# A change to a kernel

A Trainium2 kernel in raw Bass. Each change is traced through the code before it is run; then its result is given, and at the end why.

## The inputs

From the reference program:

~~~python
kernel_name = 'mk_hybrid_d1_jaxref_r4_18c4ee'
~~~

The reference program's inputs, by name, type and shape:

~~~text
L0_attn_a_x: float32 [16, 512, 256]
L0_attn_a_Wq: float32 [256, 256]
L0_attn_a_Wk: float32 [256, 256]
L0_attn_a_Wv: float32 [256, 256]
L0_attn_a_Wo: float32 [256, 256]
L0_attn_b_Wq: float32 [256, 256]
L0_attn_b_bq: float32 [256]
L0_attn_b_Wk: float32 [256, 256]
L0_attn_b_bk: float32 [256]
L0_attn_b_Wv: float32 [256, 256]
L0_attn_b_bv: float32 [256]
L0_attn_b_Wf: float32 [16, 256]
L0_attn_b_bf: float32 [16]
L0_attn_b_Wo: float32 [256, 256]
L0_attn_b_bo: float32 [256]
L0_ffn_router_w: float32 [64, 256]
L0_ffn_w_gate: float32 [64, 256, 192]
L0_ffn_w_up: float32 [64, 256, 192]
L0_ffn_w_down: float32 [64, 192, 256]
L0_ffn_ws_gate_up: float32 [256, 384]
L0_ffn_ws_down: float32 [192, 256]
~~~

## The kernel

This version passes the check below. Parts that the changes do not touch are left out, as marked.

~~~python
import math
import numpy as np
def wait(eng, sem, value):
    if not isinstance(value, int) or value > 0:
        eng.wait_ge(sem, value)
def passed_by(eng, passed):
    eng.sem_inc(passed, 1)
def walk(eng, total, trip, look_back, stages):
    deepest = max(lag for lag, _ in stages)
    lead = trip * -(-(deepest + look_back) // trip)
    def step(s, k, peeled):
        for lag, stage in stages:
# ... lines 13 to 25 left out
MAX_SLOTS = 3
ROW = ((0, 16, 32, 48, 64, 80), (64, 80, 96, 0, 16, 32))
# ... lines 28 to 36 left out
def attention_project(nc, dram, x_in, wq, wk, wv, const, ahead):
# ... lines 38 to 42 left out
    P, D, H, DK = 128, 256, 16, 16
    TPB, TRIP = 4, 8
    S = TPB * P
    SEQS = 16
    TILES = SEQS * TPB
    HALF = DK // 2
    with ExitStack() as ctx:
        def sb(name, shape, dt=fp32):
            return ctx.enter_context(nc.sbuf_tensor("a1_" + name, shape, dt))
        def pb(name, shape, dt=fp32):
            return ctx.enter_context(nc.psum_tensor("a1_" + name, shape, dt))
        def sem(name):
            return nc.alloc_semaphore("a1_" + name)
# ... lines 56 to 58 left out
        ident = const["ident_sb"]
# ... lines 60 to 63 left out
        xt = sb("xt", [P, TRIP, D])
# ... lines 65 to 70 left out
        xnT = sb("xnT", [P, 2, 2, P])
# ... lines 72 to 81 left out
        const_in, w_turned, w_copied, setup = sem("const_in"), sem("w_turned"), sem("w_copied"), sem("setup")
        x_loaded = [sem(f"x_loaded{k}") for k in range(TRIP)]
        stats_done, mv_done, ve_done, rstd_done, xn_done = (sem(n) for n in ("stats_done", "mv_done", "ve_done", "rstd_done", "xn_done"))
        x_turned, xnT_done, qk_projected, v_projected, v_copied = (sem(n) for n in ("x_turned", "xnT_done", "qk_projected", "v_projected", "v_copied"))
# ... lines 86 to 124 left out
        def _(pool):
# ... lines 126 to 128 left out
            def inverse_deviation(n, k):
# ... lines 130 to 146 left out
        def _(dve):
# ... lines 148 to 153 left out
            def statistics(n, k):
# ... lines 155 to 189 left out
        def _(act):
            for held, source in ahead:
                act.dma_start(held, source).then_inc(ahead_loaded, 16)
            def normalise(n, k):
# ... lines 194 to 197 left out
            def evacuate_x(n, k):
# ... lines 199 to 255 left out
def attention_mix(nc, dram, x_in, x_out, const):
# ... lines 257 to 260 left out
    ALU, ACT, AX = mybir.AluOpType, mybir.ActivationFunctionType, mybir.AxisListType
    P, D, H, DK, S = 128, 256, 16, 16, 512
# ... lines 263 to 266 left out
    HALF = H // 2
    VW = 2 * DK
    SHIFT_ROW = (96, 48)
    K_ALL = (98, 112)
    L_TURN, L_S, L_MIX, L_OCOPY, L_OTURN = 1, 5, 7, 8, 10
    L_ATT, L_OUT, L_STORE = (10, 12), (11, 13), 14
    def turns_in_order(order, total):
        at, n = {}, 0
# ... lines 275 to 286 left out
    with ExitStack() as ctx:
        def sb(name, shape, dt=fp32):
            return ctx.enter_context(nc.sbuf_tensor("a2_" + name, shape, dt))
        def pb(name, shape, dt=fp32):
            return ctx.enter_context(nc.psum_tensor("a2_" + name, shape, dt))
        def sem(name):
            return nc.alloc_semaphore("a2_" + name)
        woT = sb("woT", [P, 2, D])
        fill = sb("fill", [P, 2])
        ident, wo_rows = const["ident_sb"], const["wo_rows"]
# ... lines 297 to 309 left out
        attT = sb("attT", [P, 2, 4, P])
# ... lines 311 to 367 left out
        def _(sp):
# ... lines 369 to 373 left out
            def load_m(seq, u, f):
                wait(sp, m_drained, m_turn("shift", seq.ahead(4 * f + 3 + L_TURN)) + 1)
                for r in range(2):
                    row, at = SHIFT_ROW[0] + r, r * 4
# ... lines 378 to 418 left out
        def _(pool):
# ... lines 420 to 446 left out
            def load_odd(n, step):
# ... lines 448 to 454 left out
                for r in range(2):
                    row, at = SHIFT_ROW[1] + r, HALF + r * 4
# ... lines 457 to 480 left out
        def _(pe):
# ... lines 482 to 485 left out
            def max_products(t):
                def stage(n, step):
# ... lines 488 to 492 left out
                    for e in range(2):
                        rows = slice(ROW[e][0], ROW[e][0] + MAX_SLOTS * DK)
# ... lines 495 to 548 left out
            def turn_att(q):
                def stage(n, step):
# ... lines 551 to 555 left out
                    for t in range(2):
                        for c in range(2):
                            at = (2 * t + c) * P
# ... lines 559 to 578 left out
        def _(dve):
# ... lines 580 to 593 left out
            def normalise(n, step):
# ... lines 595 to 619 left out
        def _(act):
# ... lines 621 to 638 left out
            def copy_output(n, step):
# ... lines 640 to 654 left out
def moe_front(nc, tag, dram, x_in, x_out, const):
# ... lines 656 to 658 left out
    ALU, ACT, AX = mybir.AluOpType, mybir.ActivationFunctionType, mybir.AxisListType
    P, D, T, E, SF, CAP = 128, 256, 8192, 64, 192, 128
    SR = SF - P
    TILES, TPR = T // P, 4
    ROUNDS, S = TILES // TPR, TPR * P
    XB, RB = 3, 4
    OWN, EARLY_BUFFERS, KEPT_BUFFERS = 4, 4, 4
    XT = 10
    MARK = -1e30
    GROUP = 4
    GROUPS = E // GROUP
    slots, slots_f = const["slots"], const["slots_f"]
    L_NORM, L_LOGITS, L_GATE = 1, 2, 3
    EARLY = ROUNDS // 2
# ... lines 673 to 676 left out
    STEPS = shared_at(ROUNDS - 1) + 3
    with ExitStack() as ctx:
        def sb(name, shape, dt=fp32):
            return ctx.enter_context(nc.sbuf_tensor(f"{tag}f_" + name, shape, dt))
        def pb(name, shape, dt=fp32):
            return ctx.enter_context(nc.psum_tensor(f"{tag}f_" + name, shape, dt))
        def sem(name):
            return nc.alloc_semaphore(f"{tag}f_" + name)
        w_gu, w_d = const["ws_gate_up_sb"], const["ws_down_sb"]
        ident, rw_rows, spare_row = const["ident_sb"], const["rw_rows"], const["spare_row_sb"]
# ... lines 687 to 695 left out
        early, at = const["early"], 0
# ... lines 697 to 733 left out
        setup, w_turned, w_copied, pad_stored = (sem(n) for n in ("setup", "w_turned", "w_copied", "pad_stored"))
# ... lines 735 to 754 left out
        def in_turn(stages):
            for s in range(STEPS):
                for at, stage, items in stages:
                    for i in range(items):
                        if at(i) == s:
                            stage(i)
        @block.sync
        def _(sp):
# ... lines 763 to 779 left out
            sp.wait_ge(setup, 3)
            sp.dma_start(dram["rows"][T:T + P, :], zeros[:]).then_inc(pad_stored, 16)
            def load_weights(i):
                if i == 0:
                    sp.wait_ge(xn_done, TPR)
# ... lines 785 to 805 left out
        def _(pool):
            nc.gpsimd.memset(minus_half[:], -0.5).then_inc(setup, 1)
            nc.gpsimd.memset(eps[:], 1e-5).then_inc(setup, 1)
            nc.gpsimd.memset(zeros[:], 0.0).then_inc(setup, 1)
            nc.gpsimd.memset(ones[:], 1.0).then_inc(setup, 1)
            nc.gpsimd.memset(chosen[:, :, 0:1], 0.0).then_inc(setup, 1)
            nc.gpsimd.memset(later_tiles[:, 0:E], 0.0).then_inc(setup, 1)
            nc.gpsimd.memset(later_tiles[:, E:2 * E], 1.0).then_inc(setup, 1)
            pool.wait_ge(setup, 7)
            nc.gpsimd.memset(hT[SR:P, :, 1, :], 0.0).then_inc(setup, 1)
            pool.wait_ge(setup, 8)
            nc.gpsimd.memset(w_d[SR:P, 1, :], 0.0).then_inc(setup, 1)
            pool.wait_ge(setup, 9)
            def inverse_deviation(s):
                pool.wait_ge(mv_done, TPR * (s + 1))
                nc.gpsimd.tensor_tensor(var_eps[:, s % 2], mean_var[:, s % 2, :, 1:2], eps[:].rearrange("p (t o) -> p t o", o=1).to_broadcast([P, TPR, 1]),
                                        ALU.add).then_inc(ve_done, 1)
                pool.wait_ge(ve_done, s + 1)
                wait(pool, xn_done, TPR * (s - 1))
                nc.gpsimd.tensor_tensor(rstd[:, s % 2], var_eps[:, s % 2], minus_half[:].rearrange("p (t o) -> p t o", o=1).to_broadcast([P, TPR, 1]),
                                        ALU.pow).then_inc(rstd_done, 1)
            def gates(s):
                pool.wait_ge(recip_done, s + 1)
                wait(pool, row_stored[s % RB], 16 * (s // RB))
                nc.gpsimd.tensor_tensor(row[:, s % RB, :, D:], picked[:, s % 2], total[:, s % 2].to_broadcast([P, TPR, E]), ALU.mult).then_inc(gate_done, 1)
            def add(r):
                pool.wait_ge(xr_loaded[r % 2], 16 * (r // 2 + 1))
                for q in range(2):
                    half = xo[:, r % 2, 2 * q:2 * q + 2, :]
                    pool.wait_ge(down_copied, 2 * r + q + 1)
                    nc.gpsimd.tensor_tensor(half, half, xr[:, r % 2, 2 * q:2 * q + 2, :], ALU.add).then_inc(added, 1)
            in_turn([(lambda i: i, inverse_deviation, ROUNDS), (lambda i: i + L_GATE, gates, ROUNDS), (lambda r: shared_at(r) + 1, add, ROUNDS)])
        @block.vector
        def _(dve):
# ... lines 840 to 846 left out
            def statistics(s):
# ... lines 848 to 853 left out
            def aggregate(s):
                wait(dve, rstd_done, s - 1)
                wait(dve, xn_done, TPR * (s - 1))
# ... lines 857 to 859 left out
            def normalise(s):
# ... lines 861 to 863 left out
                for t in range(TPR):
                    nc.vector.tensor_scalar(row[:, s % RB, t, 0:D], x_of(s)[:, t, :], mean_var[:, s % 2, t, 0:1], rstd[:, s % 2, t],
                                            ALU.subtract, ALU.mult).then_inc(xn_done, 1)
# ... lines 867 to 874 left out
            def shift(s):
                wait(dve, exp_done, s - 1)
                nc.vector.tensor_tensor(logit[:, s % 2], ps_l[:, 0:TPR * E].rearrange("p (t e) -> p t e", e=E),
                                        top8[:, s % 2, :, 0:1].to_broadcast([P, TPR, E]), ALU.subtract).then_inc(logit_done, 1)
# ... lines 879 to 881 left out
            def pick(s):
# ... lines 883 to 886 left out
                nc.vector.tensor_reduce(total[:, s % 2], picked[:, s % 2], AX.X, ALU.add).then_inc(total_done, 1)
# ... lines 888 to 896 left out
            def reach(k):
# ... lines 898 to 902 left out
                nc.vector.tensor_tensor(reached[:, heads, :], along[0:E, :].rearrange("p (o s) -> p o s", o=1).to_broadcast([E, GROUP, CAP]),
                                        tiles_before[:, heads].rearrange("p (e o) -> p e o", o=1).to_broadcast([E, GROUP, CAP]), ALU.is_ge).then_inc(reached_done, 1)
# ... lines 905 to 919 left out
            nc.vector.scalar_tensor_tensor(number[:], ps_x[:, 0, 0:E], float(P), count[:], ALU.mult, ALU.add).then_inc(number_done, 1)
# ... lines 921 to 923 left out
            for out in (slots, slots_f):
                nc.vector.scalar_tensor_tensor(out[:], number[:], float(-P), empty[:], ALU.add, ALU.add).then_inc(slots_done, 1)
            dve.wait_ge(slots_done, 2)
        @block.scalar
        def _(act):
            def keep(q):
                def stage(s):
                    act.wait_ge(x_was_turned, 2 * s + q + 1)
                    wait(act, gated, 3 * (s - XT + 1))
                    nc.scalar.activation(x_turned[:, kept_at(s), :, 2 * q * P:2 * (q + 1) * P], ps_x[:], ACT.Copy).then_inc(x_kept, 1)
# ... lines 934 to 944 left out
            def copy_down(r):
# ... lines 946 to 949 left out
                for q in range(2):
                    act.wait_ge(down_done, 2 * r + q + 1)
                    nc.scalar.activation(xo[:, r % 2, 2 * q:2 * q + 2, :], ps_d[q][:], ACT.Copy).then_inc(down_copied, 1)
            def copy_rise(k):
                act.wait_ge(rise_ready, k + 1)
                wait(act, place_ready, k - 1)
                nc.scalar.activation(rise[:, k % 2], ps_x[0:E].rearrange("p c t -> p (c t)"), ACT.Copy).then_inc(rise_done, 1)
# ... lines 957 to 959 left out
        def _(pe):
# ... lines 961 to 963 left out
            nc.tensor.matmul(ps_l[:, 0:P], spare_row[:].to_broadcast([P, P]), ident[:], start=True, stop=True).then_inc(w_turned, 1)
            pe.wait_ge(w_copied, 4)
            pe.wait_ge(setup, 9)
            def turn_x(q):
                def stage(s):
                    pe.wait_ge(xn_done, TPR * s + 2 * q + 2)
# ... lines 970 to 1000 left out
            def down(q):
                def stage(r):
                    pe.wait_ge(h_done, 2 * (r + 1))
                    wait(pe, down_copied, 2 * (r - 1) + q + 1)
                    for t in range(2):
                        at = (2 * q + t) * P
# ... lines 1007 to 1028 left out
            def count_reached(k):
                pe.wait_ge(rise_done, GROUPS)
                pe.wait_ge(reached_done, GROUPS)
# ... lines 1032 to 1037 left out
            in_turn([(lambda i: i + L_LOGITS, logits, ROUNDS), (lambda i: i + L_NORM, turn_x(0), ROUNDS), (even, climb, GROUPS),
                     (down_at, down(0), ROUNDS), (shared_at, gate_up(0), ROUNDS), (lambda i: i + L_NORM, turn_x(1), ROUNDS), (even, find_place, GROUPS),
                     (odd, climb, GROUPS), (down_at, down(1), ROUNDS), (shared_at, gate_up(1), ROUNDS), (odd, find_place, GROUPS),
                     (shared_at, gate_up(2), ROUNDS), (lambda i: i + L_GATE, count_tiles, ROUNDS), (lambda i: STEPS - 1, count_reached, 1)])
def pair_of_weights(const, i, k):
    two = slice(2 * i, 2 * i + 2)
# ... lines 1044 to 1047 left out
def moe_experts(nc, tag, dram, x_out, const):
    import concourse.bass as bass
    from concourse import mybir
    from contextlib import ExitStack
    fp32, u32 = mybir.dt.float32, mybir.dt.uint32
    ALU, ACT, AX = mybir.AluOpType, mybir.ActivationFunctionType, mybir.AxisListType
# ... lines 1054 to 1060 stand in the diff
    with ExitStack() as ctx:
        def sb(name, shape, dt=fp32):
            return ctx.enter_context(nc.sbuf_tensor(f"{tag}e_" + name, shape, dt))
        def pb(name, shape, dt=fp32):
            return ctx.enter_context(nc.psum_tensor(f"{tag}e_" + name, shape, dt))
        def sem(name):
            return nc.alloc_semaphore(f"{tag}e_" + name)
        ident, spare_row = const["ident_sb"], const["spare_row_sb"]
# ... lines 1069 to 1092 left out
         hT_done, y1_ready, y1_done, y0_ready, y0_done) = (sem(n) for n in (
             "rows_done", "aside_done", "spread_0", "same_done", "left_done", "same_next_done", "slots_1_done", "x_turned", "xT_done", "h_ready",
             "silu_done", "h_done", "h_turned", "hT_done", "y1_ready", "y1_done", "y0_ready", "y0_done"))
        (masks_done, w_turned, w_copied) = (sem(n) for n in ("masks_done", "w_turned", "w_copied"))
        prepares = tag == "m1"
# ... lines 1098 to 1106 stand in the diff
                for lag, stage in stages:
                    if 0 <= s - lag < PAIRS:
                        stage(s - lag)
        @block.sync
        def _(sp):
# ... lines 1112 to 1118 left out
        def _(pool):
            def gather(j):
                def stage(i):
# ... lines 1122 to 1124 left out
                    pool.indirect_dma_start(xg[:, k, j, :], None, dram["rows"][:, :],
                                            bass.IndirectOffsetOnAxis(slots[:, 2 * i + j:2 * i + j + 1], 0)).then_inc(gathered[k], 16)
                return stage
            def scatter_first(i):
# ... lines 1129 to 1133 left out
                pool.indirect_dma_start(x_out[:, :], bass.IndirectOffsetOnAxis(slots[:, 2 * i:2 * i + 1], 0), y[:, i % YB, 0, :], None,
                                        compute_op=ALU.add).then_inc(scattered[0], 16)
            def scatter_second(i):
# ... lines 1137 to 1139 left out
                pool.indirect_dma_start(x_out[:, :], bass.IndirectOffsetOnAxis(slots_1[:, i:i + 1], 0), y[:, i % YB, 1, :], None,
                                        compute_op=ALU.add).then_inc(scattered[1], 16)
# ... lines 1142 to 1145 left out
        def _(pe):
            def spread_first(i):
                wait(pe, same_done, i)
                wait(pe, same_next_done, i - 1)
                nc.tensor.matmul(ps_r[:], slots_f[:, 2 * i:2 * i + 1].to_broadcast([P, P]), ident[:], start=True, stop=True).then_inc(spread_0, 1)
# ... lines 1151 to 1207 left out
        def _(act):
            def copy_x(i):
                act.wait_ge(x_turned, i + 1)
                wait(act, h_ready, 2 * (i - 1))
                nc.scalar.activation(xgT[:, i % 2], ps_x[:], ACT.Copy).then_inc(xT_done, 1)
# ... lines 1213 to 1218 left out
            def copy_h(i):
                act.wait_ge(h_turned, i + 1)
                wait(act, y0_ready, i - 1)
                nc.scalar.activation(hT[:, i % 2], ps_t[0:FH], ACT.Copy).then_inc(hT_done, 1)
            def copy_second(i):
                act.wait_ge(y1_ready, i + 1)
                wait(act, scattered[1], 16 * (i - YB + 1))
                nc.scalar.activation(y[:, i % YB, 1, :], ps_y[i % 2][:, 1, :], ACT.Copy).then_inc(y1_done, 1)
            in_turn([(L_DOWN, copy_second), (L_TURN, copy_x), (L_GU, silu(0)), (L_GU, silu(1)), (L_TURN_H, copy_h)])
            def keep_b_weights(i):
                act.wait_ge(w_turned, i + 1)
                bank = (ps_x, ps_t)[i % 2]
                if i < 3:
                    nc.scalar.activation(b_w[i][:].rearrange("p (c a) -> p c a", c=2), bank[:].rearrange("p c r a -> p c (r a)"), ACT.Copy).then_inc(w_copied, 1)
                elif i == 3:
                    nc.scalar.activation(b_w[3][:].rearrange("p (c a) -> p c a", c=2)[:, :, 0:D], bank[:].rearrange("p c r a -> p c (r a)"),
                                         ACT.Copy).then_inc(w_copied, 1)
# ... lines 1236 to 1244 left out
        def _(dve):
            nc.vector.tensor_scalar(last_rows[:], spare_row[:], float(T), None, ALU.add).then_inc(rows_done, 1)
            dve.wait_ge(rows_done, 1)
            nc.vector.tensor_scalar(aside[:], slots_f[:], -1.0, last_rows[:], ALU.mult, ALU.add).then_inc(aside_done, 1)
# ... lines 1249 to 1259 left out
            def set_aside(i):
                dve.wait_ge(same_done, i + 1)
                nc.vector.scalar_tensor_tensor(left[:, i:i + 1], aside[:, 2 * i + 1:2 * i + 2], repeated[:, i:i + 1], slots_f[:, 2 * i + 1:2 * i + 2],
                                               ALU.mult, ALU.add).then_inc(left_done, 1)
# ... lines 1264 to 1277 left out
                                                   ALU.mult, ALU.mult).then_inc(h_done, 1)
                return stage
            def copy_first(i):
                dve.wait_ge(y0_ready, i + 1)
                wait(dve, scattered[0], 16 * (i - YB + 1))
# ... lines 1283 to 1314 stand in the diff
    from contextlib import ExitStack
    fp32, bf16 = mybir.dt.float32, mybir.dt.bfloat16
    ALU, ACT, AX = mybir.AluOpType, mybir.ActivationFunctionType, mybir.AxisListType
    P, D, H, DK, B = 128, 256, 16, 16, 8
    STEPS, COLS, GROUPS = 16, 8, 64
    SG = 4
    VB = 12
    VW = 2 * DK
    VF = D + H
# ... lines 1324 to 1330 stand in the diff
        def sb(name, shape, dt=fp32):
            return ctx.enter_context(nc.sbuf_tensor("b_" + name, shape, dt))
        def pb(name, shape, dt=fp32):
            return ctx.enter_context(nc.psum_tensor("b_" + name, shape, dt))
        def sem(name):
            return nc.alloc_semaphore("b_" + name)
        xo = sb("xo", [P, B, D])
        w_q, w_k, w_o, w_vf = (const["b_w_" + m][:].rearrange("p (c a) -> p c a", c=2) for m in "qkov")
        w_qk = (w_q, w_k)
        ident = const["ident_sb"]
        later = const["later_sb"]
        upto = const["upto_sb"]
        own = const["own_sb"]
# ... lines 1344 to 1350 stand in the diff
        var_eps = sb("var_eps", [P, 2, 1])
        rstd = sb("rstd", [P, 4, 1])
        xn = sb("xn", [P, 4, D])
        xnT = sb("xnT", [P, 2, 2, SG * P])
        e_qk = sb("e_qk", [P, 2, PAIR, SG * P])
        r_qk = sb("r_qk", [P, 2, SG * P])
        q_bd = sb("q_bd", [P, 2, HALVES, SG, PAIR, P])
        kT = sb("kT", [P, 2, HALVES, SG * P])
        v_aug = sb("v_aug", [P, VB, H, VW])
        z_f = sb("z_f", [P, 2, SG, H])
        low_f = sb("low_f", [P, 2, SG, H])
        abs_f = sb("abs_f", [P, 2, SG, H])
        log_f = sb("log_f", [P, 2, SG, H])
        log_upto = sb("log_upto", [P, 2, H, STEPS])
        decay = sb("decay", [P, 3, H, STEPS])
        spread = sb("spread", [P, 2, H, STEPS, COLS])
        weight = sb("weight", [P, 2, H, P])
        o_sb = sb("o_sb", [P, 2, 4 * P])
        den = sb("den", [P, 2, H])
        att = sb("att", [P, 2, D])
        attT = sb("attT", [P, 2, 2, P])
        ps_p = pb("ps_p", [P, SG * P])
        ps_a = pb("ps_a", [P, SG * P])
# ... lines 1374 to 1380 stand in the diff
         low_done, abs_done, f_exp_done, f_log_done, log_done, upto_done, sums_ready, decay_done, spread_done, s_ready, weight_done,
         o_ready, o_copied, o_turned, den_done, att_done, att_turned, attT_done, out_ready, added) = (sem(n) for n in (
             "stats_done", "mv_done", "ve_done", "rstd_done", "xn_done", "x_turned", "xnT_done", "vf_ready", "v_copied", "f_copied",
             "p_ready", "r_done", "e_done", "phi_done", "low_done", "abs_done", "f_exp_done", "f_log_done", "log_done", "upto_done", "sums_ready",
             "decay_done", "spread_done", "s_ready", "weight_done", "o_ready", "o_copied", "o_turned", "den_done", "att_done",
             "att_turned", "attT_done", "out_ready", "added"))
        block = ctx.enter_context(nc.Block(no_gpsimd_drain=True))
        def group_rows(t, n):
            return t.rearrange("(s c) d -> s c d", s=STEPS)[:, bass.ds(n * COLS, COLS), :]
        def all_but_last(stage):
            return lambda n: stage(n) if n < GROUPS - 1 else None
        def only_last(stage):
            return lambda n: stage(n) if n == GROUPS - 1 else None
        def out_bank(n):
            return ps_w if n < GROUPS - 1 else ps_p[:].rearrange("p (i a) -> p i a", a=P)
        def in_turn(stages):
            for s in range(GROUPS + max(lag for lag, _ in stages)):
                for lag, stage in stages:
                    if 0 <= s - lag < GROUPS:
                        stage(s - lag)
        @block.sync
        def _(sp):
            def load(n):
                wait(sp, added, n - HOLD + 1)
                sp.dma_start(xt[:, n % HOLD, :], group_rows(x_in, n)).then_inc(x_loaded[n % HOLD], 16)
# ... lines 1406 to 1408 left out
            in_turn([(0, load), (HOLD - 1, store)])
        @block.gpsimd
        def _(pool):
            nc.gpsimd.memset(minus_half[:], -0.5).then_inc(setup, 1)
            nc.gpsimd.memset(eps[:], 1e-5).then_inc(setup, 1)
            pool.wait_ge(setup, 2)
            def clear_values(n):
                if n < VB:
                    nc.gpsimd.memset(v_aug[:, n, :, DK:DK + 1], 1.0).then_inc(cleared, 1)
                    nc.gpsimd.memset(v_aug[:, n, :, DK + 1:], 0.0).then_inc(cleared, 1)
            def inverse_deviation(n):
                pool.wait_ge(mv_done, n + 1)
                nc.gpsimd.tensor_tensor(var_eps[:, n % 2], mean_var[:, n % 4, 1:2], eps[:], ALU.add).then_inc(ve_done, 1)
# ... lines 1422 to 1427 stand in the diff
                nc.gpsimd.tensor_tensor(log_upto[:, n % 2], log_f[:, n // SG % 2, n % SG, :].rearrange("p (h o) -> p h o", o=1).to_broadcast([P, H, STEPS]),
                                        upto[:].rearrange("p (o t) -> p o t", o=1).to_broadcast([P, H, STEPS]), ALU.mult).then_inc(upto_done, 1)
            def expand(r):
                def stage(n):
                    if r == 0:
                        pool.wait_ge(decay_done, n + 1)
                    wait(pool, weight_done, ROWS * (n - 2) + r + 1)
                    heads = slice(4 * r, 4 * r + 4)
                    nc.gpsimd.tensor_tensor(spread[:, n % 2, heads].rearrange("p h t c -> p (h t) c"),
# ... lines 1437 to 1444 stand in the diff
                dve.wait_ge(x_loaded[n % HOLD], 16 * (n // HOLD + 1))
                nc.vector.bn_stats(stats[:, n % 2, :], xt[:, n % HOLD, :]).then_inc(stats_done, 1)
            def aggregate(n):
                dve.wait_ge(stats_done, n + 1)
                wait(dve, xn_done, n - 3)
                nc.vector.bn_aggr(mean_var[:, n % 4, :], stats[:, n % 2, :]).then_inc(mv_done, 1)
            def normalise(n):
                dve.wait_ge(rstd_done, n + 1)
                wait(dve, x_turned, n - 3)
                nc.vector.tensor_scalar(xn[:, n % 4, :], xt[:, n % HOLD, :], mean_var[:, n % 4, 0:1], rstd[:, n % 4],
                                        ALU.subtract, ALU.mult).then_inc(xn_done, 1)
# ... lines 1456 to 1462 stand in the diff
            def gate_logs(n):
                if n % SG == SG - 1:
                    u = n // SG % 2
                    dve.wait_ge(f_log_done, n // SG + 1)
                    wait(dve, upto_done, SG * (n // SG - 1))
                    nc.vector.tensor_tensor(log_f[:, u], low_f[:, u], abs_f[:, u], ALU.subtract).then_inc(log_done, 1)
            def features(n):
                sg, blk = n // SG, n % SG
                half = blk % HALVES
                dve.wait_ge(e_done, n + 1)
                wait(dve, s_ready, SG * (sg - 1))
                if blk < HALVES:
                    for j in range(PAIR):
                        last = nc.vector.scalar_tensor_tensor(q_bd[:, sg % 2, half, :, j, :], ps_p[:].rearrange("p (g t) -> p g t", t=P),
                                                              q_plus_one[:, half, j:j + 1], e_qk[:, n % 2, j, :].rearrange("p (g t) -> p g t", t=P),
                                                              ALU.add, ALU.max)
# ... lines 1479 to 1484 stand in the diff
                        dve.wait_ge(s_ready, n + 1)
                        wait(dve, o_ready, n - 1)
                    dve.wait_ge(spread_done, ROWS * n + r + 1)
                    heads = slice(4 * r, 4 * r + 4)
# ... lines 1489 to 1491 left out
            def invert(n):
                dve.wait_ge(o_turned, n + 1)
                nc.vector.reciprocal(den[:, n % 2, :], out_bank(n)[:, :, :].rearrange("p i (j w) -> p (i j) w", w=VW)[:, :, DK]).then_inc(den_done, 1)
            def divide(n):
                dve.wait_ge(den_done, n + 1)
                wait(dve, att_turned, n - 1)
                nc.vector.tensor_tensor(att[:, n % 2, :].rearrange("p (h d) -> p h d", d=DK), out_bank(n)[:, :, :].rearrange("p i (j w) -> p (i j) w", w=VW)[:, :, 0:DK],
# ... lines 1499 to 1507 stand in the diff
        def _(act):
            act.preload_act_table_set("natural_log_exp_and_others")
            def evacuate_early(n):
                if n < RAMP:
                    act.wait_ge(x_turned, n + 1)
                    nc.scalar.activation(xnT[:, n // SG % 2, :, n % SG * P:(n % SG + 1) * P], ps_w[:, 0:2, :], ACT.Copy).then_inc(xnT_done, 1)
            def evacuate_x(n):
                if n >= RAMP:
                    sg = n // SG
# ... lines 1517 to 1528 stand in the diff
                blk = n % SG
                act.wait_ge(p_ready, n + 1)
                nc.scalar.activation(r_qk[:, n % 2, :], ps_p[:], ACT.Relu, bias=minus_b[:, blk:blk + 1], scale=-1.0).then_inc(r_done, 1)
                act.wait_ge(r_done, n + 1)
# ... lines 1533 to 1539 left out
            def gate_exponentials(n):
                if n % SG == SG - 1:
                    u = n // SG % 2
                    act.wait_ge(abs_done, n // SG + 1)
                    nc.scalar.activation(abs_f[:, u], abs_f[:, u], ACT.Exp).then_inc(f_exp_done, 1)
                    act.wait_ge(f_exp_done, n // SG + 1)
                    nc.scalar.activation(abs_f[:, u], abs_f[:, u], ACT.Ln, bias=1.0).then_inc(f_log_done, 1)
            def decays(n):
                act.wait_ge(sums_ready, n + 1)
                wait(act, spread_done, ROWS * (n - 2))
                nc.scalar.activation(decay[:, n % 3].rearrange("p h t -> p (h t)"), ps_a[:, 0:D], ACT.Exp).then_inc(decay_done, 1)
            def copy_output(n):
                act.wait_ge(o_ready, n + 1)
                wait(act, o_turned, n - 1)
                nc.scalar.activation(o_sb[:, n % 2, :], ps_o[:].rearrange("p i a -> p (i a)"), ACT.Identity, bias=den_eps[:]).then_inc(o_copied, 1)
            def copy_att(n):
# ... lines 1556 to 1562 stand in the diff
            def project_values(n):
# ... lines 1564 to 1573 stand in the diff
                    pe.wait_ge(xn_done, n + 1)
                    wait(pe, xnT_done, n)
                    for c in range(2):
                        last = nc.tensor.transpose(ps_w[:, c, :], xn[:, n % 4, c * P:(c + 1) * P], ident[:])
                    last.then_inc(x_turned, 1)
            def turn_x(n):
# ... lines 1580 to 1585 stand in the diff
                        last = nc.tensor.transpose(ps_a[:, c * P:(c + 1) * P], xn[:, n % 4, c * P:(c + 1) * P], ident[:])
                    last.then_inc(x_turned, 1)
            def sum_logs(n):
# ... lines 1589 to 1594 stand in the diff
                sg, blk = n // SG, n % SG
                pe.wait_ge(xnT_done, SG * (sg + 1))
                wait(pe, phi_done, n)
                nc.tensor.matmul(ps_p[:], w_qk[blk // HALVES][:, 0, blk % HALVES * P:(blk % HALVES + 1) * P], xnT[:, sg % 2, 0, :], start=True, stop=False)
            def last_features(n):
                sg, blk = n // SG, n % SG
                nc.tensor.matmul(ps_p[:], w_qk[blk // HALVES][:, 1, blk % HALVES * P:(blk % HALVES + 1) * P], xnT[:, sg % 2, 1, :], start=False, stop=True).then_inc(p_ready, 1)
            def scores(n):
                sg, g = n // SG, n % SG
                pe.wait_ge(phi_done, SG * (sg + 1))
                wait(pe, weight_done, ROWS * n)
                for half in range(HALVES):
                    for r in range(ROWS):
                        rows = slice(32 * r, 32 * r + 32)
                        last = nc.tensor.matmul(ps_s[r][:, half, :], kT[rows, sg % 2, half, g * P:(g + 1) * P],
                                                q_bd[rows, sg % 2, half, g, :, :].rearrange("p j t -> p (j t)"), start=True, stop=True)
                last.then_inc(s_ready, 1)
            def mix_values(n):
                pe.wait_ge(weight_done, ROWS * (n + 1))
                wait(pe, o_copied, n)
                for i in range(4):
                    for j in range(4):
                        h = 4 * i + j
                        last = nc.tensor.matmul(ps_o[VW * j:VW * (j + 1), i, :], v_aug[:, n % VB, h, :], weight[:, n % 2, place(h), :], start=True, stop=True)
                last.then_inc(o_ready, 1)
            def turn_output(n):
                pe.wait_ge(o_copied, n + 1)
                pe.wait_ge(xnT_done, RAMP)
                if n < GROUPS - 1:
                    wait(pe, added, n)
                else:
                    pe.wait_ge(phi_done, GROUPS)
                for i in range(4):
                    last = nc.tensor.transpose(out_bank(n)[:, i, :], o_sb[:, n % 2, i * P:(i + 1) * P], ident[:])
                last.then_inc(o_turned, 1)
            def turn_att(n):
                pe.wait_ge(att_done, n + 1)
                for c in range(2):
                    last = nc.tensor.transpose(out_bank(n)[:, c, :], att[:, n % 2, c * P:(c + 1) * P], ident[:])
                last.then_inc(att_turned, 1)
# ... lines 1635 to 1643 stand in the diff
                     (L_OUT - 1, only_last(turn_att)), (L_OUT - 1, only_last(project_out))])
def held_constants(nc, ctx, a):
    from concourse import mybir
    fp32 = mybir.dt.float32
    P, D, E, SF, STEPS = 128, 256, 64, 192, 16
    held, ahead = {}, []
    def hold(name, shape):
        held[name] = ctx.enter_context(nc.sbuf_tensor("held_" + name, shape, fp32))
        return held[name]
    def rows(w):
        return w.rearrange("(c p) d -> p c d", p=P)
    hold("ident_sb", [P, P])
    ahead.append((hold("wo_rows", [P, 2, D])[:], rows(a["L0_attn_a_Wo"])))
# ... lines 1657 to 1666 left out
    for i, m in enumerate("qkov"):
        w = hold("b_w_" + m, [P, 2 * D if m != "v" else 2 * (D + STEPS)])
        ahead.append((w[:, 0:2 * D].rearrange("p (c d) -> p c d", c=2), rows(a["L0_attn_b_W" + m])))
    ahead.append((hold("b_f_rows", [STEPS, D])[:], a["L0_attn_b_Wf"]))
    columns = hold("b_qk", [P, 4])
    for i, m in enumerate("qk"):
        for c in range(2):
            ahead.append((columns[:, 2 * i + c:2 * i + c + 1], a["L0_attn_b_b" + m][c * P:(c + 1) * P].rearrange("(p o) -> p o", o=1)))
    for name, parts in (("b_vf", "vf"), ("b_o", "o")):
        tile, at = hold(name, [P, sum(a["L0_attn_b_b" + m].shape[0] for m in parts)]), 0
        for m in parts:
            bias = a["L0_attn_b_b" + m]
# ... lines 1679 to 1688 stand in the diff
def program(nc, a):
    from concourse import mybir
    from contextlib import ExitStack
    fp32, bf16, u32 = mybir.dt.float32, mybir.dt.bfloat16, mybir.dt.uint32
    P, D, T, E, SEQS, S = 128, 256, 8192, 64, 16, 512
    SPARE, F = P, 192
    OWN, EARLY, KEPT = 4, 4, 4
    GU, WD = 2 * 2 * 2 * F, 2 * 2 * D
    def scratch(name, shape, dt=fp32):
        return nc.dram_tensor(name, shape, dt).ap()
    split = {"parts": scratch("parts", (SEQS, 12, P, S), bf16), "v": scratch("v", (T, D))}
    routed = {"rows": scratch("rows", (T + SPARE, D + E))}
# ... lines 1701 to 1703 left out
    def mixture(tag, x_in, x_out, x_stored):
        with (nc.sbuf_tensor(tag + "_slots", [P, E], u32) as slots, nc.sbuf_tensor(tag + "_slots_f", [P, E], fp32) as slots_f,
              nc.sbuf_tensor(tag + "_own", [P, OWN * (GU + WD) - WD], fp32) as own, nc.sbuf_tensor(tag + "_early", [P, EARLY * (GU + WD)], fp32) as early,
              nc.sbuf_tensor(tag + "_kept", [P, KEPT * (GU + WD)], fp32) as kept):
            buffers = []
            for memory, n in ((own, OWN), (early, EARLY), (kept, KEPT)):
                for k in range(n):
                    at = k * (GU + WD) - (WD if memory is own and k > 0 else 0)
# ... lines 1712 to 1719 left out
    with nc.cleanup_on_exit(), ExitStack() as ctx:
        held, ahead = held_constants(nc, ctx, a)
# ... lines 1722 to 1726 left out
        with (nc.sbuf_tensor("first_qs", [P, 16, S], bf16) as first_qs, nc.sbuf_tensor("first_ks", [P, 16, S], bf16) as first_ks,
              nc.sbuf_tensor("second", [P, 2 * 16 * S], bf16) as second):
# ... lines 1729 to 1740 left out
def constants():
    P, S, DK, T = 128, 512, 16, 8192
# ... lines 1743 to 1761 left out
def kernel(**inputs):
# ... lines 1763 to 1772 left out
    tokens, features = 16 * 512, 256
# ... lines 1774 to 1777 left out
~~~

## The check

Each version is built for the chip and then run in the instruction-level simulator with its race detector on. The run must end, and the outputs must be finite and agree with the reference within bounds. A version can fail by a data race, a semaphore race, a deadlock, NaN or inf, wrong values, a read of memory that it has not written, or a refusal by the build. The simulator fills memory that was never written with NaN and refuses most reads of bytes that still belong to an earlier tile.

## Change 1, to the kernel above

~~~diff
--- before.py
+++ after.py
@@ -1054,7 +1054,7 @@
     P, D, T, E, F = 128, 256, 8192, 64, 192
     PAIRS, C = E // 2, 2
     FH = F // C
-    DK, H, VF, TERMS, FAR, NO_EXP = 16, 16, 256 + 16, 3, -1e30, -1e4
+    DK, H, VF, FAR, NO_EXP = 16, 16, 256 + 16, -1e30, -1e4
     WB, XB, YB, DB = len(const["w_buffers"]), 8, 4, 6
     slots, slots_f = const["slots"], const["slots_f"]
     L_SAME, L_TURN, L_GU, L_TURN_H, L_DOWN, L_SCATTER = 2, 3, 4, 5, 6, 7
@@ -1098,9 +1098,8 @@
         b_w = [const["b_w_" + m] for m in "qkov"]
         f_rows = const["b_f_rows"]
         if prepares:
-            b_rest = sb("b_rest", [P, VF + D])
             odd_even, far = sb("odd_even", [P, 2]), sb("far", [P, 2])
-            den_row, first_row = sb("den_row", [P, 1]), sb("first_row", [P, 1])
+            den_row = sb("den_row", [P, 1])
         block = ctx.enter_context(nc.Block(no_gpsimd_drain=True))
         def in_turn(stages):
             for s in range(PAIRS + max(lag for lag, _ in stages)):
@@ -1283,32 +1282,20 @@
                 nc.vector.tensor_copy(y[:, i % YB, 0, :], ps_y[i % 2][:, 0, :]).then_inc(y0_done, 1)
             in_turn([(L_SAME, compare), (L_SAME, compare_next), (L_SAME, set_aside), (L_SAME, set_aside_next), (L_GU, hidden(0)), (L_DOWN, copy_first), (L_GU, hidden(1))])
             if prepares:
-                b_qk, b_vf, b_o, head_rows = const["b_qk"], const["b_vf"], const["b_o"], const["head_rows_sb"]
-                b_terms, plus_one = const["b_terms"], const["b_plus_one"]
+                b_qk, b_vf, head_rows, plus_one = const["b_qk"], const["b_vf"], const["head_rows_sb"], const["b_plus_one"]
                 nc.vector.tensor_reduce(odd_even[:], head_rows[:].rearrange("p (i j) -> p j i", j=2), AX.X, ALU.add).then_inc(masks_done, 1)
                 nc.vector.tensor_reduce(den_row[:], ident[:, DK:P:2 * DK], AX.X, ALU.add).then_inc(masks_done, 1)
-                nc.vector.tensor_reduce(first_row[:], ident[:, 0:32 * TERMS:32], AX.X, ALU.add).then_inc(masks_done, 1)
                 nc.vector.tensor_scalar(const["b_minus_qk"][:], b_qk[:], -1.0, None, ALU.mult).then_inc(masks_done, 1)
                 nc.vector.tensor_scalar(plus_one[:], b_qk[:], 1.0, None, ALU.add).then_inc(masks_done, 1)
-                nc.vector.tensor_copy(b_rest[:, 0:D], b_vf[:, 0:D]).then_inc(masks_done, 1)
-                nc.vector.tensor_copy(b_rest[:, D:VF].rearrange("p (r h j) -> p r h j", r=4, h=2),
+                nc.vector.tensor_copy(const["b_f_turned"][:].rearrange("p (r h j) -> p r h j", r=4, h=2),
                                       b_vf[:, D:VF].rearrange("p (h r j) -> p r h j", r=4, h=2)).then_inc(masks_done, 1)
-                nc.vector.tensor_copy(b_rest[:, VF:], b_o[:]).then_inc(masks_done, 1)
-                dve.wait_ge(masks_done, 8)
+                dve.wait_ge(masks_done, 5)
                 nc.vector.tensor_scalar(const["b_den_eps"][:], den_row[:], 1e-6, None, ALU.mult).then_inc(masks_done, 1)
                 nc.vector.tensor_scalar(const["b_no_exp"][:], odd_even[:], -NO_EXP, NO_EXP, ALU.mult, ALU.add).then_inc(masks_done, 1)
                 nc.vector.tensor_scalar(far[:], odd_even[:], -FAR, FAR, ALU.mult, ALU.add).then_inc(masks_done, 1)
-                nc.vector.tensor_copy(const["b_first_rows"][:], first_row[:].to_broadcast([P, P])).then_inc(masks_done, 1)
-                nc.vector.tensor_copy(b_terms[:], b_rest[:]).then_inc(masks_done, 1)
-                dve.wait_ge(masks_done, 13)
+                dve.wait_ge(masks_done, 8)
                 for half in range(2):
                     nc.vector.tensor_scalar(const["b_q_plus_one"][:, half, :], far[:], plus_one[:, half:half + 1], None, ALU.add).then_inc(masks_done, 1)
-                for i in range(TERMS - 1):
-                    rows = slice(0, 32 * (TERMS - 1 - i))
-                    dve.wait_ge(masks_done, 13 + (0 if i == 0 else 2 + 2 * i))
-                    nc.vector.tensor_tensor(b_rest[rows, :], b_rest[rows, :], b_terms[rows, :], ALU.subtract).then_inc(masks_done, 1)
-                    dve.wait_ge(masks_done, 13 + 2 + 2 * i + 1)
-                    nc.vector.tensor_copy(b_terms[rows, :], b_rest[rows, :]).then_inc(masks_done, 1)
 def forget_attention(nc, x_in, x_out, const):
     import concourse.bass as bass
     from concourse import mybir
@@ -1324,7 +1311,7 @@
     ROWS, HALVES, PAIR = 4, 2, 2
     HOLD = 18
     RAMP = 8
-    L_NORM, L_TURN, L_VF, L_LOGS, L_FEED, L_PHI, L_UPTO, L_EXPAND, L_S, L_PV, L_OUT, L_ADD = 1, 2, 3, 4, 6, 7, 8, 10, 11, 12, 13, 14
+    L_NORM, L_TURN, L_VF, L_LOGS, L_FEED, L_PHI, L_UPTO, L_EXPAND, L_S, L_PV, L_OUT, L_ADD, L_BIAS = 1, 2, 3, 4, 6, 7, 8, 10, 11, 12, 13, 14, 9
     def place(h):
         return h % 8 // PAIR * 4 + h // 8 * PAIR + h % PAIR
     with ExitStack() as ctx:
@@ -1344,7 +1331,7 @@
         minus_half = sb("minus_half", [P, 1])
         eps = sb("eps", [P, 1])
         minus_b, plus_one, no_exp, q_plus_one = (const["b_" + n] for n in ("minus_qk", "plus_one", "no_exp", "q_plus_one"))
-        first_rows, b_terms, den_eps = (const["b_" + n] for n in ("first_rows", "terms", "den_eps"))
+        den_eps, bias_v, bias_f, bias_o = const["b_den_eps"], const["b_vf"][:, 0:D], const["b_f_turned"], const["b_o"]
         xt = sb("xt", [P, HOLD, D])
         stats = sb("stats", [P, 2, 6])
         mean_var = sb("mean_var", [P, 4, 2])
@@ -1374,7 +1361,7 @@
         ps_s = [pb(f"ps_s{u}", [P, HALVES, PAIR * P]) for u in range(ROWS)]
         ps_o = pb("ps_o", [P, 4, P])
         ps_w = pb("ps_w", [P, 4, P])
-        setup, cleared = (sem(n) for n in ("setup", "cleared"))
+        setup, cleared, f_biased, x_biased = (sem(n) for n in ("setup", "cleared", "f_biased", "x_biased"))
         x_loaded = [sem(f"x_loaded{k}") for k in range(HOLD)]
         stored = const["x3_stored"]
         (stats_done, mv_done, ve_done, rstd_done, xn_done, x_turned, xnT_done, vf_ready, v_copied, f_copied, p_ready, r_done, e_done, phi_done,
@@ -1422,6 +1409,14 @@
                 pool.wait_ge(ve_done, n + 1)
                 wait(pool, xn_done, n - 3)
                 nc.gpsimd.tensor_tensor(rstd[:, n % 4], var_eps[:, n % 2], minus_half[:], ALU.pow).then_inc(rstd_done, 1)
+            def add_bias(n):
+                pool.wait_ge(xn_done, n + 1)
+                nc.gpsimd.tensor_tensor(xt[:, n % HOLD, :], xt[:, n % HOLD, :], bias_o[:], ALU.add).then_inc(x_biased, 1)
+            def gate_bias(n):
+                if n % SG == SG - 1:
+                    u = n // SG % 2
+                    pool.wait_ge(f_copied, n + 1)
+                    nc.gpsimd.tensor_tensor(z_f[:, u], z_f[:, u], bias_f[:].rearrange("p (o h) -> p o h", o=1).to_broadcast([P, SG, H]), ALU.add).then_inc(f_biased, 1)
             def log_gates(n):
                 pool.wait_ge(log_done, n // SG + 1)
                 wait(pool, sums_ready, n - 1)
@@ -1437,8 +1432,8 @@
                                             decay[:, n % 3, heads].rearrange("p h (t o) -> p (h t) o", o=1).to_broadcast([P, 4 * STEPS, COLS]),
                                             own[:].rearrange("p (o t) -> p o t", o=1).to_broadcast([P, 4, P]), ALU.mult).then_inc(spread_done, 1)
                 return stage
-            in_turn([(0, inverse_deviation), (1, clear_values), (L_UPTO, log_gates), (L_EXPAND, expand(0)), (L_EXPAND, expand(1)), (L_EXPAND, expand(2)),
-                     (L_EXPAND, expand(3))])
+            in_turn([(0, inverse_deviation), (1, clear_values), (L_VF, gate_bias), (L_UPTO, log_gates), (L_EXPAND, expand(0)), (L_EXPAND, expand(1)),
+                     (L_EXPAND, expand(2)), (L_EXPAND, expand(3)), (L_BIAS, add_bias)])
         @block.vector
         def _(dve):
             def statistics(n):
@@ -1456,7 +1451,7 @@
             def negative_gates(n):
                 if n % SG == SG - 1:
                     u = n // SG % 2
-                    dve.wait_ge(f_copied, n + 1)
+                    dve.wait_ge(f_biased, n // SG + 1)
                     nc.vector.tensor_scalar(low_f[:, u], z_f[:, u], 0.0, None, ALU.min).then_inc(low_done, 1)
                     dve.wait_ge(low_done, n // SG + 1)
                     nc.vector.scalar_tensor_tensor(abs_f[:, u], low_f[:, u], 2.0, z_f[:, u], ALU.mult, ALU.subtract).then_inc(abs_done, 1)
@@ -1479,6 +1474,13 @@
                 else:
                     last = nc.vector.scalar_tensor_tensor(kT[:, sg % 2, half, :], ps_p[:], plus_one[:, blk:blk + 1], e_qk[:, n % 2, 0, :], ALU.add, ALU.max)
                 last.then_inc(phi_done, 1)
+            def keep_values(n):
+                dve.wait_ge(vf_ready, n + 1)
+                if n < VB:
+                    dve.wait_ge(cleared, 2 * (n + 1))
+                wait(dve, o_ready, n - VB + 1)
+                nc.vector.tensor_tensor(v_aug[:, n % VB, :, 0:DK], ps_a[:, 0:D].rearrange("p (h d) -> p h d", d=DK),
+                                        bias_v.rearrange("p (h d) -> p h d", d=DK), ALU.add).then_inc(v_copied, 1)
             def weigh(r):
                 def stage(n):
                     if r == 0:
@@ -1499,9 +1501,10 @@
                                         den[:, n % 2, :].rearrange("p (h o) -> p h o", o=1).to_broadcast([P, H, DK]), ALU.mult).then_inc(att_done, 1)
             def add(n):
                 dve.wait_ge(out_ready, n + 1)
+                dve.wait_ge(x_biased, n + 1)
                 wait(dve, stored[n % B], 16 * (n // B))
                 nc.vector.tensor_tensor(xo[:, n % B, :], out_bank(n)[:, :, :].rearrange("p i a -> p (i a)")[:, D:2 * D], xt[:, n % HOLD, :], ALU.add).then_inc(added, 1)
-            in_turn([(L_ADD, all_but_last(add)), (L_ADD - 1, only_last(add)), (0, statistics), (0, aggregate), (L_NORM, normalise), (L_PHI, features),
+            in_turn([(L_ADD, all_but_last(add)), (L_ADD - 1, only_last(add)), (0, statistics), (0, aggregate), (L_NORM, normalise), (L_VF, keep_values), (L_PHI, features),
                      (L_S, weigh(0)), (L_S, weigh(1)), (L_S, weigh(2)), (L_OUT, all_but_last(invert)), (L_OUT, all_but_last(divide)),
                      (L_OUT - 1, only_last(invert)), (L_OUT - 1, only_last(divide)), (L_S, weigh(3)), (L_VF, negative_gates), (L_LOGS, gate_logs)])
         @block.scalar
@@ -1517,12 +1520,8 @@
                     act.wait_ge(x_turned, n + 1)
                     wait(act, p_ready, SG * (sg - 1))
                     nc.scalar.activation(xnT[:, sg % 2, :, n % SG * P:(n % SG + 1) * P], ps_a[:, 0:D].rearrange("p (c t) -> p c t", c=2), ACT.Copy).then_inc(xnT_done, 1)
-            def evacuate_values(n):
+            def keep_gates(n):
                 act.wait_ge(vf_ready, n + 1)
-                if n < VB:
-                    act.wait_ge(cleared, 2 * (n + 1))
-                wait(act, o_ready, n - VB + 1)
-                nc.scalar.activation(v_aug[:, n % VB, :, 0:DK], ps_a[:, 0:D].rearrange("p (h d) -> p h d", d=DK), ACT.Copy).then_inc(v_copied, 1)
                 wait(act, log_done, n // SG - 1)
                 nc.scalar.activation(z_f[:, n // SG % 2, n % SG, :], ps_a[:, D:VF], ACT.Copy).then_inc(f_copied, 1)
             def exponentials(n):
@@ -1556,7 +1555,7 @@
                 act.wait_ge(att_turned, n + 1)
                 wait(act, out_ready, n - 1)
                 nc.scalar.activation(attT[:, n % 2], out_bank(n)[:, 0:2, :], ACT.Copy).then_inc(attT_done, 1)
-            in_turn([(L_TURN - 1, evacuate_early), (L_VF, evacuate_values), (L_PV, copy_output), (L_TURN, evacuate_x), (L_LOGS, gate_exponentials), (L_UPTO, decays),
+            in_turn([(L_TURN - 1, evacuate_early), (L_VF, keep_gates), (L_PV, copy_output), (L_TURN, evacuate_x), (L_LOGS, gate_exponentials), (L_UPTO, decays),
                      (L_OUT, all_but_last(copy_att)), (L_OUT - 1, only_last(copy_att)), (L_FEED, exponentials)])
         @block.tensor
         def _(pe):
@@ -1564,10 +1563,10 @@
                 sg, at = n // SG, n % SG * P
                 pe.wait_ge(xnT_done, n + 1)
                 wait(pe, f_copied, n)
+                wait(pe, v_copied, n)
                 wait(pe, decay_done, n + L_VF - L_UPTO)
-                nc.tensor.matmul(ps_a[:, 0:VF], first_rows[:], b_terms[:, 0:VF], start=True, stop=False)
                 for c in range(2):
-                    last = nc.tensor.matmul(ps_a[:, 0:VF], xnT[:, sg % 2, c, at:at + P], w_vf[:, c, :], start=False, stop=c == 1)
+                    last = nc.tensor.matmul(ps_a[:, 0:VF], xnT[:, sg % 2, c, at:at + P], w_vf[:, c, :], start=c == 0, stop=c == 1)
                 last.then_inc(vf_ready, 1)
             def turn_early(n):
                 if n < RAMP:
@@ -1580,6 +1579,7 @@
                 if n >= RAMP:
                     pe.wait_ge(xn_done, n + 1)
                     wait(pe, f_copied, n + L_TURN - L_VF + 1)
+                    wait(pe, v_copied, n + L_TURN - L_VF + 1)
                     wait(pe, xnT_done, n)
                     wait(pe, decay_done, n + L_TURN - L_UPTO)
                     for c in range(2):
@@ -1589,6 +1589,7 @@
                 pe.wait_ge(upto_done, n + 1)
                 pe.wait_ge(xnT_done, min(n + L_UPTO - L_TURN + 1, GROUPS))
                 pe.wait_ge(f_copied, min(n + L_UPTO - L_VF + 1, GROUPS))
+                pe.wait_ge(v_copied, min(n + L_UPTO - L_VF + 1, GROUPS))
                 wait(pe, decay_done, n)
                 nc.tensor.matmul(ps_a[:, 0:D], later[:], log_upto[:, n % 2].rearrange("p h t -> p (h t)"), start=True, stop=True).then_inc(sums_ready, 1)
             def first_features(n):
@@ -1635,9 +1636,8 @@
             def project_out(n):
                 pe.wait_ge(attT_done, n + 1)
                 out = out_bank(n)[:, :, :].rearrange("p i a -> p (i a)")[:, D:2 * D]
-                nc.tensor.matmul(out, first_rows[:], b_terms[:, VF:], start=True, stop=False)
                 for c in range(2):
-                    last = nc.tensor.matmul(out, attT[:, n % 2, c, :], w_o[:, c, :], start=False, stop=c == 1)
+                    last = nc.tensor.matmul(out, attT[:, n % 2, c, :], w_o[:, c, :], start=c == 0, stop=c == 1)
                 last.then_inc(out_ready, 1)
             in_turn([(L_TURN - 1, turn_early), (L_VF, project_values), (L_S, scores), (L_PV, mix_values), (L_TURN, turn_x), (L_OUT, all_but_last(turn_output)), (L_OUT - 1, only_last(turn_output)),
                      (L_FEED, first_features), (L_UPTO, sum_logs), (L_OUT, all_but_last(turn_att)), (L_FEED, last_features), (L_OUT, all_but_last(project_out)),
@@ -1679,10 +1679,8 @@
             n = bias.shape[0]
             ahead.append((tile[:, at:at + n], bias.rearrange("(o n) -> o n", o=1).to_broadcast([P, n])))
             at += n
-    for name, shape in (("b_den_eps", [P, 1]), ("b_no_exp", [P, 2]), ("b_minus_qk", [P, 4]), ("b_plus_one", [P, 4]), ("b_q_plus_one", [P, 2, 2])):
+    for name, shape in (("b_den_eps", [P, 1]), ("b_no_exp", [P, 2]), ("b_minus_qk", [P, 4]), ("b_plus_one", [P, 4]), ("b_q_plus_one", [P, 2, 2]), ("b_f_turned", [P, STEPS])):
         hold(name, shape)
-    for name, n in (("b_first_rows", P), ("b_terms", D + STEPS + D)):
-        held[name] = ctx.enter_context(nc.sbuf_tensor("held_" + name, [P, n], mybir.dt.bfloat16))
     for name in ("spare_row", "later", "upto", "own", "head_rows"):
         ahead.append((hold(name + "_sb", list(a[name].shape))[:], a[name]))
     return held, ahead
~~~

### Trace

1. Hunks in order.
- moe_experts: `TERMS`, `b_rest`, `first_row` go. The `masks_done` chain is shortened (waits 8→5, 13→8). A new held tile `b_f_turned` [128, 16] is written from `b_vf[:, D:VF]`.
- `L_BIAS` = 9 is added; new names `bias_v`, `bias_f`, `bias_o`; new semaphores `f_biased`, `x_biased`.
- GpSimd: `add_bias` (xt += bias_o, lag 9) and `gate_bias` (z_f += bias_f, lag 3).
- VectorE: `negative_gates` waits on `f_biased`; new `keep_values` (lag 3) reads `ps_a[:, 0:D]`, writes `v_aug`, increments `v_copied`; `add` waits on `x_biased`.
- ScalarE: `evacuate_values` becomes `keep_gates`, which reads only `ps_a[:, D:VF]`.
- TensorE: bias matmuls go, `start=c == 0`; waits on `v_copied` in `project_values`, `turn_x`, `sum_logs`.
- held_constants: `b_first_rows` and `b_terms` go, `b_f_turned` comes.

2. The `masks_done` count. The increments before the first wait are `odd_even`, `den_row`, `b_minus_qk`, `plus_one`, `b_f_turned`: five, so `wait_ge(masks_done, 5)` covers all of them. Then `b_den_eps`, `b_no_exp`, `far` bring it to 8, and `wait_ge(masks_done, 8)` precedes the read of `far`. The removed loop carried only waits for its own `b_rest` and `b_terms`. The last two writes, to `b_q_plus_one`, have no wait behind them in the block; the block's exit lies between them and forget_attention, and the builder's code for that is not printed.

3. First writers of the new names. `b_f_turned` is written whole (4·2·2 = 16 = STEPS columns) under `if prepares`. `b_vf` has D + H = 272 columns and `b_o` has D, both filled by the `ahead` DMAs broadcast to 128 partitions. The bias for the gates keeps the `(h r j)` to `(r h j)` reorder it had in `b_rest`. All three have a writer before forget_attention.

4. The readers of `ps_a`. The tile is `pb("ps_a", [P, SG * P])`: 512 fp32, 2048 bytes a partition, one bank, on all 128 partitions. `project_values(n)` writes columns 0 to 271 and ends with `last.then_inc(vf_ready, 1)`. Two engines now read the result:
- VectorE `keep_values(n)`: `dve.wait_ge(vf_ready, n + 1)`, then reads `ps_a[:, 0:D]`, bytes 0 to 1023.
- ScalarE `keep_gates(n)`: `act.wait_ge(vf_ready, n + 1)`, then reads `ps_a[:, D:VF]`, bytes 1024 to 1087.
Before the change both reads stood on ScalarE, one after the other. Does any line keep the two engines apart now?

5. Trip n = 0. `keep_values(0)` waits `vf_ready >= 1` and `cleared >= 2`; `wait(dve, o_ready, -11)` is skipped. `keep_gates(0)` waits `vf_ready >= 1`; `wait(act, log_done, -1)` is skipped. `cleared` comes from GpSimd memsets, unrelated to ScalarE. Could earlier waits on either queue order them? VectorE, up to step s = 3, has waited on `x_loaded`, `stats_done`, `rstd_done`; `wait(dve, x_turned, n - 3)` is skipped for n ≤ 2. None follows `keep_gates(0)`. ScalarE in step 3 runs `evacuate_early(2)`, which waits `x_turned >= 3`, then `keep_gates(0)`. `turn_early(2)` waits `xn_done >= 3`, from `normalise(2)`, which VectorE issues just before `keep_values(0)`. So no chain passes through `v_copied` to ScalarE or through `f_copied` to VectorE. Both reads are released by the same increment.

6. Middle and last trips. For n = 30, `keep_values` adds `o_ready >= 19` and `keep_gates` adds `log_done >= 6`, which is `gate_logs(23)`. Both events concern older groups. For n = 63 the values are `o_ready >= 52` and `log_done >= 14`. On VectorE `negative_gates(n)`, which depends on `f_copied` through `f_biased`, stands after `keep_values(n)` in the stage list. The pair is unordered on these trips too.

7. Is a read against a read at disjoint columns a fault? The Trainium skill, PSUM — Partial Sum Buffer, states that any two different engines on one bank and quadrant at once raise a collision error, ScalarE read with VectorE read included, whether they touch the same bytes or disjoint columns, and that the readers can get wrong data. Both reads span all four quadrants of the one bank. This is a PSUM bank conflict with nothing ordering it, first at n = 0.

8. The writers of `ps_a`. `project_values(n)` waits `f_copied >= n` and `v_copied >= n`. `turn_x(n)` waits both at n + 2 − 3 + 1 = n, so `turn_x(8)` follows `keep_values(7)`, the reader of `project_values(7)` from the same step 10. `sum_logs(n)` waits both at min(n + 6, 64): `sum_logs(0)` in step 8 needs `keep_values(5)`, also step 8. The other ScalarE readers, `evacuate_x` and `decays`, follow TensorE writes that waited for `v_copied`, and `project_values(n)` waits for `xnT_done` and `decay_done` before it raises `vf_ready`, so they do not meet `keep_values`. These accesses are ordered.

9. Deadlock? In step s TensorE issues `project_values(s-3)` second, after `turn_early`; it needs `v_copied >= s-3`, from step s−1. VectorE reaches `keep_values(s-3)` after `add(s-14)`, which needs `out_ready` and `x_biased` from step s−1 or earlier. `gate_bias(3)` in step 6 needs `keep_gates(3)`, which needs only `vf_ready >= 4`. `add_bias(n)` at lag 9 needs `xn_done >= n + 1`, from lag 1. Only `add(63)` runs at lag 13, still after 9. No cycle appears.

10. `add_bias` on `xt`. It follows `normalise(n)` by `xn_done`; `statistics(n)` and the load precede that through `stats_done`, `mv_done`, `rstd_done`. `add(n)` waits `x_biased >= n + 1`, and `load(n + 18)` waits `added >= n + 1`. The slot is held in order, and xo = out + x + bias_o as before.

11. `gate_bias` on `z_f[:, u]`. For n = 3 it waits `f_copied >= 4`, all four rows written. `negative_gates(3)` waits `f_biased >= 1`. The slot is rewritten by `keep_gates(8)`, which waits `log_done >= 1`, from `gate_logs(3)`, downstream of `abs_done` through `f_log_done`. The rewrite comes after every reader. Its GpSimd neighbours touch other tiles, and all its operands are in SBUF.

12. Operands and flags. `keep_values` has one PSUM input and one SBUF input, shapes [128, 16, 16]; it carries over the `cleared` and `o_ready` waits. `mix_values(n)` at lag 12 follows `sum_logs(n+3)` from the step before on TensorE, which waited `v_copied >= n + 9` (capped at 64), so `v_aug` is ready. `start=c == 0` opens each group in place of the removed matmul; in `project_out` it clears bits only, and columns 256 to 511 are overwritten then accumulated. SBUF use shrinks.

13. Weighing. Counts, values and slot reuse close. One fault remains: `keep_values(n)` on VectorE and `keep_gates(n)` on ScalarE read the single bank `ps_a` after the same `vf_ready` increment with no order between them, from the first trip on, whatever the schedule. The bytes are disjoint and both are reads, so a checker that looked only at bytes would let it through; one that tracks banks should stop at n = 0. The forecast is a PSUM bank conflict.

Verdict before the run: it fails with a data race (chance of passing: 17 in 100).

### Result

The version failed with a data race.

~~~text
PsumBankConflict: PSUM bank conflict (core 0): DVE READ(b_ps_a) and the earlier Activation READ(b_ps_a) both use PSUM bank 1, partitions 0-31, and nothing orders them: the earlier instruction is Activation instruction #1767 and engine DVE is only synchronized with Activation instructions through #1765.
Prior Instruction I-16026 : ACT Activation wait:S[b_vf_ready]>=1 out=[dt.float32@b_z_f_set:[[128, 128], [1, 16]]] in=[dt.float32@b_ps_a_set+256:[[512, 128], [1, 16]], 0, 1, 0] func=ActivationFunctionType.Copy  update:S[b_f_copied]++1
Current Instruction I-13814 : DVE TensorTensor wait:S[b_cleared]>=2 out=[dt.float32@b_v_aug_set:[[6144, 128], [32, 16], [1, 16]]] in=[dt.float32@b_ps_a_set:[[512, 128], [1, 256]], dt.float32@held_b_vf_set:[[272, 128], [1, 256]]] op=AluOpType.add  update:S[b_v_copied]++1
~~~

## Trying a fix

Steps 4 to 7 found this. The message's Activation READ, I-16026 at `b_ps_a` offset 256 with update `b_f_copied`, is `keep_gates(0)`; its DVE READ, I-13814 with `b_cleared` >= 2 and update `b_v_copied`, is `keep_values(0)`. VectorE knew ScalarE through #1765, not #1767. One order between the two is missing.

~~~diff
--- before.py
+++ after.py
@@ -1522,4 +1522,5 @@
                     nc.scalar.activation(xnT[:, sg % 2, :, n % SG * P:(n % SG + 1) * P], ps_a[:, 0:D].rearrange("p (c t) -> p c t", c=2), ACT.Copy).then_inc(xnT_done, 1)
             def keep_gates(n):
+                act.wait_ge(v_copied, n + 1)
                 act.wait_ge(vf_ready, n + 1)
                 wait(act, log_done, n // SG - 1)
~~~

`keep_gates(n)` now waits for `v_copied` to reach n + 1, so the two reads of `ps_a` follow one another on every trip. The new risk is a cycle. Ahead of `keep_values(n)` in step n + 3 VectorE needs `add`, `normalise` and `vf_ready`, which rest on ScalarE work of earlier steps, and `turn_early` needs only `normalise`. None needs `keep_gates(n)`. A fault behind the first report, or in left-out lines, is the remaining doubt. Chance of passing: 88 in 100.

The patched version passed the check.

The run confirms the added order and shows no second fault; the patched version was not run on a chip. The patch cures the fault by placing `keep_gates(n)` after `keep_values(n)`, and so also after what `keep_values(n)` waits for. `keep_values(n)` could instead wait for `f_copied` to reach n + 1; that version was not run. The forecast's "`turn_early` needs only `normalise`" is false: it also has `wait(pe, xnT_done, n)`, which `evacuate_early` of the step before meets. The doubt about left-out lines was a guess.

## Why change 1 failed

The rule that decides the case comes from the Trainium skill, PSUM — Partial Sum Buffer: two engines on one bank and quadrant at once collide, read against read and disjoint columns included. In the kernel before the change both reads stood in `evacuate_values`, on ScalarE alone, so that engine's queue kept them apart.

A chip would be harmed when the reads overlap: that page reports status 1004 and wrong read data (not run here).

The trace in hindsight. Steps 4 to 7 decided it and hold. Step 2 has a false sentence: it says that the removed loop carried only waits for its own `b_rest` and `b_terms`, but its wait for `masks_done` at 13 + 2 + 1 = 16 also covered the two `b_q_plus_one` increments. Step 12 names `sum_logs(n+3)` for every n, but for n above 60 there is none; there the last one, `sum_logs(63)`, had already waited for `v_copied` at 64. Neither has a part in this failure. Step 2 rested on the unprinted block exit for the last `b_q_plus_one` writes, and step 3 on the wait for the `ahead` DMAs, which is not printed; the patched version leaves those lines alone and passes in the simulator. The result settles the doubt in step 13: the checker tracks banks and quadrants, not bytes alone, and counts a read against a read. The trace named no second fault, and the run of the patched version showed none.

To carry over. When a change leaves two engines with accesses to the same PSUM bank and quadrant, reads included, check that semaphores order the two. A shared wait on the producer does not order two readers, and disjoint columns do not make the overlap safe.
